# A change to a kernel

A Trainium2 kernel in raw Bass. Each change is traced through the code before it is run; then its result is given, and at the end why.

## The inputs

The reference program's inputs, by name, type and shape:

~~~text
x: float32 [6250, 64]
src: int32 [206250]
dst: int32 [206250]
edge_attr_16: float32 [206250, 16]
L0_gnn_We: float32 [2, 16, 64]
L0_gnn_be: float32 [2, 64]
L0_gnn_Wpre: float32 [2, 128, 64]
L0_gnn_bpre: float32 [2, 64]
L0_gnn_Wpost: float32 [2, 448, 64]
L0_gnn_bpost: float32 [2, 64]
L0_gnn_Wlin: float32 [2, 64, 64]
L0_gnn_blin: float32 [2, 64]
L0_gnn_gamma: float32 [2, 64]
L0_gnn_beta: float32 [2, 64]
~~~

## The kernel

This version passes the check below. Parts that the changes do not touch are left out, as marked.

~~~python
import concourse.bass as bass
from concourse import mybir
from contextlib import ExitStack
P = 128
# ... lines 5 to 12 stand in the diff
XSLOTS = 4
NT = -(-N // P)
NL = N - (NT - 1) * P
CHUNK = 625
NCH = E // CHUNK
ZROW = P * COLS
SW = 3 * F
NEG = GC * ED
CW = NEG + 2 * GC
BIG = 1.0e38
EPS = 1e-5
def gnn_program(nc, x, src, dst, ea, We, be, Wpre, bpre, Wpost, bpost, Wlin, blin, gamma, beta, out):
# ... lines 25 to 27 left out
    AX = mybir.AxisListType
# ... lines 29 to 31 left out
    with ctx:
        def sb(name, shape, dt=f32):
            return ctx.enter_context(nc.sbuf_tensor(name, shape, dt))
        def sem(name):
            return ctx.enter_context(nc.semaphore(name))
        comb = sb("comb", [P, NG, NEG + GC])
        src_all = sb("src_all", [P, COLS], i32)
        x_all = sb("x_all", [P, NT, F])
        o_all = sb("o_all", [P, NT, F])
        states = sb("states", [P, SLOTS, GC, SW])
        rows = sb("rows", [P, SLOTS * CHUNK])
        stage = sb("stage", [P, SLOTS, CW])
        idx = sb("idx", [P, SLOTS, GC], i32)
# ... lines 45 to 47 left out
        ident = sb("ident", [P, P])
# ... lines 49 to 85 left out
        before = sb("before", [P, 2, P])
        carryT = sb("carryT", [P, 2, P])
        s1 = sb("s1", [P, 4, NT])
        stat = sb("stat", [P, 4, F])
        t1 = sb("t1", [P, 2, F])
        flat = states[:, :, :, :].rearrange("p a b c -> p (a b c)")
        dst_i = flat[:, 0:COLS].bitcast(i32)
        dst_f = flat[:, COLS:2 * COLS]
        same = flat[:, 2 * COLS:3 * COLS]
        fst = flat[0:1, 3 * COLS:3 * COLS + NCH].bitcast(i32)
# ... lines 96 to 102 stand in the diff
        diag2 = tsb[:, 0, :].rearrange("p (a b) -> p a b", a=2)
        zrow = fixr[0:1, :]
        gath = rows[:, 0:SLOTS * GC * F].rearrange("p (s c) -> p s c", s=SLOTS)
        chunks = rows[:, :].bitcast(i32).rearrange("p (s c) -> p s c", s=SLOTS)
        agg = rows[:, 0:NSLOTS * SW].rearrange("p (s c) -> p s c", s=NSLOTS)
        nidx = idx[:, :, :].rearrange("p a b -> p (a b)")
        bcolw = before[0:F, :, :]
# ... lines 110 to 117 stand in the diff
        cidx_ready, chunk_counted, le_done = sem("cidx_ready"), sem("chunk_counted"), sem("le_done")
        chunk_got = [sem(f"chunk_got{s}") for s in range(SLOTS)]
        masks_ready = sem("masks_ready")
        w_col, w_t, w_tc, w_p, w_pc = sem("w_col"), sem("w_t"), sem("w_tc"), sem("w_p"), sem("w_pc")
        ends_ready, starts_ps = sem("ends_ready"), sem("starts_ps")
        onehot_ready, onehot_used = sem("onehot_ready"), sem("onehot_used")
        link_in, link_ps, logs_ready, logsum_ps = sem("link_in"), sem("link_ps"), sem("logs_ready"), sem("logsum_ps")
        x_ready, x_chunk, x_relu, x_scaled, pair_staged, pair_T, pair_Tc, pair_y, pair_yc = (sem(n) for n in (
            "x_ready", "x_chunk", "x_relu", "x_scaled", "pair_staged", "pair_T", "pair_Tc", "pair_y", "pair_yc"))
        y_stored = sem("y_stored")
        idx_staged, const_staged, ea_T, ea_Tc, h_ready, state_done = (sem(n) for n in (
            "idx_staged", "const_staged", "ea_T", "ea_Tc", "h_ready", "state_done"))
        got = [sem(f"got{s}") for s in range(SLOTS)]
        stored = [sem(f"stored{s}") for s in range(SLOTS)]
        tail_T, tail_used, carry_T, carry_back = sem("tail_T"), sem("tail_used"), sem("carry_T"), sem("carry_back")
        fix_got, fix_ready, fix_stored = sem("fix_got"), sem("fix_ready"), sem("fix_stored")
        nidx_staged, nx_staged, mean_ready, node_T, node_Tc, node_o, node_done = (sem(n) for n in (
            "nidx_staged", "nx_staged", "mean_ready", "node_T", "node_Tc", "node_o", "node_done"))
        agg_got = [sem(f"agg_got{s}") for s in range(NSLOTS)]
        mean_ps, sq_in, sq_ready, var_ps, var_in, std_ready = (sem(n) for n in (
            "mean_ps", "sq_in", "sq_ready", "var_ps", "var_in", "std_ready"))
        turn = sem("turn")
        res_ready, res_stored = sem("res_ready"), sem("res_stored")
        def linker(eng, s):
            n = [0]
            def link(ins):
                n[0] += 1
# ... lines 145 to 157 stand in the diff
            return isinstance(i, int)
        def is0(i):
            return known(i) and i == 0
        def ahead(i, s, k, slots, total):
            if known(i) and slots * i + s + k >= total:
                return None
# ... lines 164 to 171 stand in the diff
        def stage_pairs(eng, copy, l, before_put):
            def put(i, s):
                before_put(i, s)
                if known(i) and 2 * i + s == PAIRS:
                    copy(xp[:, s, 0:F], x_all[:, NT - 1, :]).then_inc(pair_staged, 1)
                else:
                    copy(xp[:, s, :], x_all[:, bass.ds(4 * i + 2 * s, 2), :].rearrange("p a b -> p (a b)")).then_inc(pair_staged, 1)
            def take(i, s):
                n = STEPS * l + s
                k = F if known(i) and 2 * i + s == PAIRS else P
                eng.wait_ge(pair_T, n + 1 + 2 * i)
                if l > 0 or not is0(i):
                    eng.wait_ge(pair_y, n - 1 + 2 * i)
                copy(tsb[0:k, s, 0:P], t_ps[0:k, s, 0:P]).then_inc(pair_Tc, 1)
# ... lines 186 to 189 left out
            def step(i, s):
                if ahead(i, s, 2, 2, STEPS):
                    put(*ahead(i, s, 2, 2, STEPS))
                if ahead(i, s, 1, 2, STEPS):
                    take(*ahead(i, s, 1, 2, STEPS))
# ... lines 195 to 197 left out
        def _(sp):
            sp.dma_start(fst[0:1, :], dst.rearrange("(c k) -> k c", k=CHUNK)[0:1, :], allow_slow_non_contiguous=True).then_inc(fst_in, 16)
            sp.wait_ge(pool_step, 4)
            cut = (P - 1) // 16 * 16
            def load_columns(tile, dram, s):
                v = dram[0:(P - 1) * COLS].rearrange("(p c) -> p c", c=COLS)
# ... lines 204 to 218 stand in the diff
                sp.dma_start(we[:, l, :], We[l, :, :]).then_inc(w_in, 16)
                sp.dma_start(bd1[0:F, l, 0:F], Wpre[l, 0:F, :]).then_inc(w_in, 16)
                sp.dma_start(bd1[F:2 * F, l, F:2 * F], Wpre[l, 0:F, :]).then_inc(w_in, 16)
                sp.dma_start(bcol[:, l, 0:1], be[l, :].rearrange("(f o) -> f o", o=1), allow_slow_non_contiguous=True).then_inc(w_in, 16)
# ... lines 223 to 246 stand in the diff
                for t0 in range(0, NT - 1, third):
                    sp.wait_ge(pair_yc, STEPS * l + (t0 + third) // 2)
                    sp.dma_start(y_dram[t0 * P:(t0 + third) * P, :].rearrange("(t p) f -> p t f", p=P),
                                 o_all[:, t0:t0 + third, :]).then_inc(y_stored, 16)
# ... lines 251 to 260 stand in the diff
            for k, (t0, t1_) in enumerate(norm_chunks):
                sp.wait_ge(res_ready, k + 1)
                if t1_ < NT:
                    sp.dma_start(out[t0 * P:t1_ * P, :].rearrange("(t p) f -> p t f", p=P), o_all[:, t0:t1_, :]).then_inc(res_stored, 16)
                else:
                    sp.dma_start(out[t0 * P:N, :], o_all[0:NL, t0, :]).then_inc(res_stored, 16)
            sp.wait_ge(res_stored, 16 * len(norm_chunks))
            sp.wait_ge(zero_in, 16)
            for s in range(SLOTS):
                sp.wait_ge(stored[s], 16 * uses(LAYERS, s, NG))
            sp.wait_ge(fix_stored, 16 * LAYERS)
        @block.gpsimd
        def _(pool):
            lg = LASTC // GC
# ... lines 275 to 286 left out
            link(pool.affine_select(out=ident[:, :], in_=ident[:, :], compare_op=ALU.not_equal, fill=1.0,
                               base=0, pattern=[[-1, P]], channel_multiplier=1))
            link(pool.affine_select(out=shiftm[:, :], in_=shiftm[:, :], compare_op=ALU.not_equal, fill=1.0,
                               base=-1, pattern=[[1, P]], channel_multiplier=-1))
            link(pool.affine_select(out=wrapm[:, :], in_=wrapm[:, :], compare_op=ALU.not_equal, fill=1.0,
                               base=1 - P, pattern=[[-1, P]], channel_multiplier=1))
            link(pool.affine_select(out=bdmask[:, :], in_=bdmask[:, :], compare_op=ALU.is_ge, fill=0.0,
# ... lines 294 to 300 stand in the diff
                if not is0(i):
                    pool.wait_ge(chunk_counted, SLOTS * (i - 1) + s + 1)
                pool.sem_inc(turn, 1)
# ... lines 304 to 309 stand in the diff
                    pool.wait_ge(chunk_counted, NT)
                else:
                    pool.wait_ge(node_T, 2 * NT * l)
                    pool.wait_ge(mean_ready, NT * l)
                def gather(i, s):
                    pool.wait_ge(idx_staged, NG * l + s + 1 + SLOTS * i)
# ... lines 316 to 322 stand in the diff
                for s in range(SLOTS):
                    pool.wait_ge(stored[s], 16 * uses(l + 1, s, NG))
                pool.wait_ge(zero_in, 16)
                pool.indirect_dma_start(fixr[:, :], None, st_dram,
                                        bass.IndirectOffsetOnAxis(ap=fix_i[:, 0:1], axis=0)).then_inc(fix_got, 16)
                pool.wait_ge(fix_ready, l + 1)
                pool.indirect_dma_start(st_dram, bass.IndirectOffsetOnAxis(ap=fix_i[:, 0:1], axis=0),
                                        fixr[:, :], None).then_inc(fix_stored, 16)
                pool.wait_ge(fix_stored, 16 * (l + 1))
                pool.wait_ge(h_ready, NG * (l + 1))
                def node_rows(i, s):
                    n = NT * l + s
                    pool.wait_ge(nidx_staged, n + 1 + NSLOTS * i)
                    if not is0(i):
                        pool.wait_ge(node_T, 2 * (n + 1) + 2 * NSLOTS * (i - 1))
                        pool.wait_ge(mean_ready, n + 1 + NSLOTS * (i - 1))
                    pool.sem_inc(turn, 1)
                    pool.indirect_dma_start(agg[:, s, :], None, st_dram,
                                            bass.IndirectOffsetOnAxis(ap=nidx[:, s:s + 1], axis=0)).then_inc(agg_got[s], 16)
                around(pool, NT, NSLOTS, node_rows, tail=0)
        @block.scalar
        def _(act):
            link = linker(act, act_step)
            def stage_chunk(i, s):
                act.wait_ge(le_done, SLOTS * i + s + 1)
                act.activation(idx[:, s, 0:1], le[:, bass.ds(SLOTS * i + s, 1)], ACT.Relu, bias=minus1[:, 0:1]).then_inc(cidx_ready, 1)
            def count(i, s):
                act.wait_ge(chunk_got[s], 16 * i + 16)
                t = SLOTS * i + s
                act.activation(chunks[:, s, :].bitcast(f32), chunks[:, s, :], ACT.Sign, bias=nidh[:, bass.ds(t, 1)],
                               scale=-1.0, accum_out=sg[:, bass.ds(t, 1)]).then_inc(chunk_counted, 1)
# ... lines 354 to 357 left out
            full, half = NT // SLOTS, NT // SLOTS // 2
# ... lines 359 to 366 left out
            act.activation(o_all[:, :, :], x_all[:, :, :], ACT.Square).then_inc(sq_ready, 1)
            act.wait_ge(var_in, 1)
            act.activation(s1[:, 2, :], s1[:, 1, :], ACT.Sqrt).then_inc(std_ready, 1)
            with act.Fori(half, full - 1) as i:
                for s in range(SLOTS):
                    chunk_step(i, s)
            for n in range((full - 1) * SLOTS, NT):
# ... lines 374 to 380 stand in the diff
                    act.activation(stage[:, s, NEG + GC:CW], comb[:, g, NEG:NEG + GC].rearrange("p o c -> p (o c)"),
                                   ACT.Copy, bias=-BIG, scale=BIG).then_inc(const_staged, 1)
                def take(i, s):
                    n = NG * l + s + SLOTS * i
# ... lines 385 to 387 left out
                    act.copy(eaT[:, s % 2, :], t_ps[:, s % 2, 0:P]).then_inc(ea_Tc, 1)
                for s in range(SLOTS):
                    stage_idx(0, s)
                    stage_const(0, s)
                take(0, 0)
                def step(i, s):
# ... lines 394 to 411 stand in the diff
                    stage_x(0, s)
                def step(i, s):
                    n = NT * l + s
                    act.wait_ge(node_T, 2 * n + 2 + 2 * NSLOTS * i)
                    if l > 0 or not is0(i) or s >= 2:
                        act.wait_ge(node_o, n - 1 + NSLOTS * i)
                    act.copy(tsb[:, s % 2, :], t_ps[:, s % 2, 0:2 * P]).then_inc(node_Tc, 1)
                    if ahead(i, s, XSLOTS, NSLOTS, NT):
                        stage_x(*ahead(i, s, XSLOTS, NSLOTS, NT))
                    if ahead(i, s, NSLOTS, NSLOTS, NT):
                        stage_idx(i + 1, s)
# ... lines 423 to 428 left out
            def norm(l):
                for k, (t0, t1_) in enumerate(norm_chunks):
                    act.wait_ge(sq_in, 1 + len(norm_chunks) * l + k + 1)
                    act.activation(x_all[:, t0:t1_, :], o_all[:, t0:t1_, :], ACT.Square).then_inc(sq_ready, 1)
                act.wait_ge(var_in, l + 2)
                act.activation(stat[:, 2, :], stat[:, 1, :], ACT.Sqrt).then_inc(std_ready, 1)
            def project(l):
                def relu(i, s):
# ... lines 437 to 439 left out
                    k = 1 if known(i) and CH * i == NT - 1 else CH
                    act.activation(x_all[:, bass.ds(CH * i, k), :], o_all[:, bass.ds(CH * i, k), :], ACT.Relu).then_inc(x_relu, 1)
                    act.wait_ge(x_relu, i + 1)
                    act.sem_inc(turn, 1)
# ... lines 444 to 452 stand in the diff
                    logs()
                nodes(l)
                norm(l)
                if l + 1 < LAYERS:
                    project(l + 1)
        @block.vector
        def _(dve):
# ... lines 460 to 471 stand in the diff
            link(dve.tensor_copy(nid[:, :], nidi[:, :]))
            dve.tensor_scalar(nidh[:, :], nid[:, :], 0.5, None, ALU.add)
            link(dve.tensor_copy(iorow[:, :], iorow_i[:, :]))
            dve.wait_ge(first_ready, 1)
            link(dve.tensor_copy(first_b[:, :], o_ps[:, 0, 0:NCH]))
            def le_step(i, s):
# ... lines 478 to 480 left out
                dve.tensor_scalar(o_ps[:, s % 2, 0:NCH], first_b[:, :], nid[:, bass.ds(t, 1)], None,
                                  ALU.is_le, ALU.add, accum_out=le[:, bass.ds(t, 1)]).then_inc(le_done, 1)
            around(dve, NT, SLOTS, le_step, tail=0)
            dve.wait_ge(x_loaded, 32)
# ... lines 485 to 497 stand in the diff
                    dve.wait_ge(w_p, 4 * l)
                dve.tensor_copy(bcolw[:, :, :], bcol[:, l, :].unsqueeze(2).broadcast_to([F, 2, P])).then_inc(w_col, 1)
                dve.wait_ge(w_t, 2 * l + 1)
                dve.tensor_copy(weT[:, :, :], h_ps[0:F, 0, 0:ED].unsqueeze(1).broadcast_to([F, GC, ED])).then_inc(w_tc, 1)
                dve.wait_ge(w_t, 2 * l + 2)
                dve.tensor_copy(wT[:, :, :], h_ps[0:F, 1, :].rearrange("p (a b) -> p a b", a=4)).then_inc(w_tc, 1)
                dve.wait_ge(w_p, 4 * l + 4)
                dve.tensor_tensor(bd[:, l, :].rearrange("p (j f) -> p j f", j=GC),
                                  h_ps[:, 2, 0:F].unsqueeze(1).broadcast_to([P, GC, F]),
                                  bdmask[:, :].unsqueeze(2).broadcast_to([P, GC, F]), ALU.mult)
# ... lines 508 to 513 stand in the diff
                dve.tensor_tensor(o_all[:, bass.ds(4 * i + 2 * s, k), :].rearrange("p a b -> p (a b)"), o_ps[:, s, 0:k * F],
                                  wide_rows[:, l, 0:k, :].rearrange("p a b -> p (a b)"), ALU.add).then_inc(pair_yc, 1)
            dve.wait_ge(x_ready, 1)
            dve.wait_ge(w_pc, LAYERS)
            first, pair_step = stage_pairs(dve, dve.tensor_copy, 0, lambda i, s: None)
            first()
            def first_y(i, s):
                pair_step(i, s)
                y_out(0, i, s)
            around(dve, STEPS, 2, first_y)
            dve.wait_ge(dst_in, 48)
# ... lines 525 to 532 stand in the diff
            link(dve.tensor_copy(small[:, 3:4], pidx_i[:, 0:1]))
            dve.tensor_scalar(small[:, 4:5], small[:, 3:4], float(COLS), -1.0, ALU.mult, ALU.add)
            link(dve.tensor_scalar(small[:, 12:13], small[:, 3:4], 1.0, None, ALU.min))
            link(dve.tensor_tensor(small[:, 5:6], small[:, 4:5], small[:, 2:3], ALU.add))
            link(dve.tensor_copy(fix_i[:, :], small[:, 5:6]))
            dve.memset(states[:, SLOTS - 1, GC - 1, :], 0.0).then_inc(link_in, 1)
# ... lines 539 to 545 left out
            dve.tensor_scalar(diag2[:, 1, :], ident[:, :], small[:, 11:12], None, ALU.mult).then_inc(link_in, 1)
# ... lines 547 to 553 left out
            dve.wait_ge(chunk_counted, NT)
# ... lines 555 to 557 left out
            dve.tensor_tensor(ends[:, :], ends[:, :], chrow[:, :], ALU.add).then_inc(ends_ready, 1)
# ... lines 559 to 571 left out
            def one_hot(i, s):
# ... lines 573 to 576 left out
                dve.tensor_scalar(oh[:, s % 2, P:P + NT], iorow[:, 0:NT], dhi[:, 0, bass.ds(t, 1)], None, ALU.is_equal).then_inc(onehot_ready, 1)
            around(dve, NT, SLOTS, one_hot, tail=0)
            def amplify():
                dve.wait_ge(logs_ready, 2)
                dve.wait_ge(logsum_ps, 1)
                link(dve.tensor_reduce(small[:, 13:14], o_ps[:, 1, 0:2], AX.X, ALU.add))
                link(dve.tensor_scalar(small[:, 14:15], small[:, 13:14], 1.0 / N, None, ALU.mult))
                link(dve.reciprocal(small[:, 15:16], small[:, 14:15]))
                link(dve.tensor_scalar(amp[:, :], amp[:, :], small[:, 15:16], None, ALU.mult))
            def edges(l):
                def step(i, s):
# ... lines 588 to 594 stand in the diff
                        last = states[:, s, c - 1, :] if c else states[:, (s - 1) % SLOTS, GC - 1, :]
                        h = h_ps[:, s, c * F:(c + 1) * F]
                        one = stage[:, s, NEG + c:NEG + c + 1]
                        neg = stage[:, s, NEG + GC + c:NEG + GC + c + 1]
                        for k, (mask, op0, op1) in enumerate(((neg, ALU.add, ALU.max), (neg, ALU.subtract, ALU.min),
                                                              (one, ALU.mult, ALU.add))):
                            dve.scalar_tensor_tensor(out=states[:, s, c, k * F:(k + 1) * F], in0=last[:, k * F:(k + 1) * F],
                                                     scalar=mask, in1=h, op0=op0, op1=op1).then_inc(state_done, 1)
# ... lines 603 to 608 left out
                dve.tensor_tensor_scan(carryT[0:F, 1, :], links[0:F, 1, :], before[0:F, 1, :], 0.0, ALU.mult, ALU.add).then_inc(carry_T, 1)
# ... lines 610 to 613 left out
                dve.tensor_tensor(fixr[:, 2 * F:SW], fixr[:, 2 * F:SW], t_ps[:, 1, 2 * F:SW], ALU.add).then_inc(fix_ready, 1)
            def nodes(l):
                def mean(i, s):
                    n = NT * l + s
                    dve.wait_ge(agg_got[s], 16 * uses(l, s, NT, NSLOTS) + 16 + 16 * i)
                    if l > 0 or not is0(i) or s >= XSLOTS:
                        dve.wait_ge(node_T, 2 * (n + 1 - XSLOTS) + 2 * NSLOTS * i)
                    dve.tensor_scalar(xp[:, s % XSLOTS, 0:F], agg[:, s, 2 * F:SW], rcnt[:, bass.ds(NSLOTS * i + s, 1)], None, ALU.mult).then_inc(mean_ready, 1)
                def output(i, s):
                    n = NT * l + s
                    t = NSLOTS * i + s
                    dve.wait_ge(node_o, n + 1 + NSLOTS * i)
                    dve.scalar_tensor_tensor(out=t1[:, s % 2, :], in0=o_ps[:, s % 2, F:2 * F], scalar=amp[:, bass.ds(t, 1)],
                                             in1=wide_rows[:, l, 2, :], op0=ALU.mult, op1=ALU.add).then_inc(node_done, 1)
# ... lines 628 to 637 stand in the diff
                link(dve.tensor_reduce(stat[:, 0, :], h_ps[:, 0, :].rearrange("p (a f) -> p f a", f=F), AX.X, ALU.add))
                link(dve.tensor_scalar(stat[:, 0, :], stat[:, 0, :], 1.0 / N, None, ALU.mult))
                def rows_of(ap, k):
                    return ap.unsqueeze(1).broadcast_to([P, k, F])
                for t0, t1_ in norm_chunks:
                    o = o_all[:, t0:t1_, :]
# ... lines 644 to 646 left out
                dve.tensor_scalar(stat[:, 1, :], stat[:, 1, :], 1.0 / N, EPS, ALU.mult, ALU.add).then_inc(var_in, 1)
                dve.wait_ge(std_ready, l + 2)
                link(dve.reciprocal(stat[:, 3, :], stat[:, 2, :]))
                link(dve.tensor_tensor(stat[:, 3, :], stat[:, 3, :], wide_rows[:, l, 3, :], ALU.mult))
                if last:
                    dve.wait_ge(x_loaded, 64)
                    for t0, t1_ in norm_chunks:
# ... lines 654 to 656 left out
                        dve.scalar_tensor_tensor(out=o, in0=o, scalar=0.0, in1=x_all[:, t0:t1_, :],
                                                 op0=ALU.max, op1=ALU.add).then_inc(res_ready, 1)
                    return
                def scale(i):
                    k = 1 if known(i) and CH * i == NT - 1 else CH
                    o = o_all[:, bass.ds(CH * i, k), :]
                    dve.tensor_tensor(o, o, rows_of(stat[:, 3, :], k), ALU.mult).then_inc(x_scaled, 1)
                    dve.wait_ge(x_scaled, i + 1)
                    dve.tensor_tensor(o, o, rows_of(wide_rows[:, l, 4, :], k), ALU.add).then_inc(x_chunk, 1)
                def step(i, s):
                    if s == 0 and not (known(i) and CH * (i + 2) >= NT):
                        scale(i + 2)
                    y_out(l + 1, i, s)
# ... lines 670 to 672 left out
            for l in range(LAYERS):
# ... lines 674 to 677 left out
                norm(l, l + 1 == LAYERS)
        @block.tensor
        def _(pe):
            pe.wait_ge(first_bc, 2)
# ... lines 682 to 696 stand in the diff
                for k in range(4):
                    m = pe.matmul(h_ps[:, 3, k * F:(k + 1) * F], wT[:, k, :], w64[:, l, 1, :], start=True, stop=True)
                m.then_inc(w_p, 1)
                pe.wait_ge(w_col, l + 1)
                for k, j in enumerate((0, 0, 1)):
                    to = h_ps[:, 2, (k + 1) * F:(k + 2) * F]
# ... lines 703 to 705 left out
                pe.matmul(h_ps[:, 3, 4 * F:6 * F], ones[0:1, :], brow[0:1, l, 2:4, :].rearrange("p a b -> p (a b)"), start=True, stop=True).then_inc(w_p, 1)
            def project(l):
                def turn(i, s):
# ... lines 709 to 712 left out
                    if known(i) and 2 * i + s == PAIRS:
                        pe.transpose(t_ps[0:F, s, 0:P], xp[:, s, 0:F], ident[:, :]).then_inc(pair_T, 1)
                    else:
                        pe.transpose(t_ps[:, s, 0:P], xp[:, s, :], ident[:, :]).then_inc(pair_T, 1)
                def step(i, s):
                    n = STEPS * l + s
                    if ahead(i, s, 1, 2, STEPS):
                        turn(*ahead(i, s, 1, 2, STEPS))
                    pe.wait_ge(pair_Tc, n + 1 + 2 * i)
                    if not is0(i) or l:
                        pe.wait_ge(pair_yc, n - 1 + 2 * i)
                    k = F if known(i) and 2 * i + s == PAIRS else P
                    pe.matmul(o_ps[:, s, 0:k], tsb[0:k, s, 0:P], bd1[0:k, l, 0:k], start=True, stop=True).then_inc(pair_y, 1)
                turn(0, 0)
                around(pe, STEPS, 2, step)
            pe.wait_ge(w_pc, LAYERS)
# ... lines 729 to 738 left out
            def hist(i, s):
# ... lines 740 to 742 left out
                last = isinstance(i, int) and t == NT - 1
# ... lines 744 to 751 left out
            def edges(l):
                def turn(i, s):
# ... lines 754 to 757 left out
                    pe.transpose(t_ps[:, s % 2, 0:P], stage[:, s, 0:NEG], ident[:, :]).then_inc(ea_T, 1)
                turn(0, 0)
                def step(i, s):
                    if ahead(i, s, 1, SLOTS, NG):
                        turn(*ahead(i, s, 1, SLOTS, NG))
                    pe.wait_ge(ea_Tc, NG * l + s + 1 + SLOTS * i)
                    if not is0(i) or l:
# ... lines 765 to 776 stand in the diff
                pe.transpose(t_ps[0:F, 0, P:2 * P], tail[:, P:SW], ident[:, :]).then_inc(tail_T, 1)
                pe.wait_ge(carry_T, l + 1)
                pe.transpose(t_ps[:, 1, 0:P], carryT[:, 0, :], ident[:, :]).then_inc(carry_back, 1)
                pe.transpose(t_ps[:, 1, P:P + F], carryT[0:F, 1, :], ident[0:F, 0:F]).then_inc(carry_back, 1)
            def sum_tiles(bank, tile, t0, start):
                if known(t0) and t0 == NT - 1:
                    return pe.matmul(h_ps[:, bank, 0:F], ones[0:NL, :], tile[0:NL, NT - 1, :], start=start, stop=True)
                return pe.matmul(h_ps[:, bank, :], ones[:, :], tile[:, bass.ds(t0, 8), :].rearrange("p a b -> p (a b)"), start=start, stop=False)
            def nodes(l):
                def turn(i, s):
                    n = NT * l + s
                    pe.wait_ge(mean_ready, n + 1 + NSLOTS * i)
                    pe.wait_ge(nx_staged, n + 1 + NSLOTS * i)
                    if not is0(i) or l or s >= 2:
                        pe.wait_ge(node_Tc, n - 1 + NSLOTS * i)
                    if is0(i) and s < 2:
                        pe.wait_ge(fix_ready, l + 1)
                    pe.transpose(t_ps[:, s % 2, 0:P], agg[:, s, 0:P], ident[:, :]).then_inc(node_T, 1)
                    pe.transpose(t_ps[:, s % 2, P:2 * P], xp[:, s % XSLOTS, :], ident[:, :]).then_inc(node_T, 1)
                def step(i, s):
                    n = NT * l + s
                    if ahead(i, s, 1, NSLOTS, NT):
                        turn(*ahead(i, s, 1, NSLOTS, NT))
                    pe.wait_ge(node_Tc, n + 1 + NSLOTS * i)
                    if not is0(i) or l or s >= 2:
                        pe.wait_ge(node_done, 2 * n - 2 + 2 * NSLOTS * i)
                    pe.matmul(o_ps[:, s % 2, 0:P], tsb[:, s % 2, 0:P], rw[:, l, 0:2, :].rearrange("p a b -> p (a b)"), start=True, stop=False)
                    pe.matmul(o_ps[:, s % 2, 0:P], tsb[:, s % 2, P:2 * P], rw[:, l, 2:4, :].rearrange("p a b -> p (a b)"), start=False, stop=True).then_inc(node_o, 1)
                    if s == 3 and not is0(i):
                        pe.wait_ge(node_done, 2 * NT * l + 2 * NSLOTS * i)
                        sum_tiles(0, o_all, NSLOTS * (i - 1), known(i) and i == 1)
# ... lines 808 to 811 left out
                sum_tiles(0, o_all, NT - 1, False).then_inc(mean_ps, 1)
            def squares(l):
                for k, (t0, t1_) in enumerate(norm_chunks):
                    pe.wait_ge(sq_ready, 1 + len(norm_chunks) * l + k + 1)
# ... lines 816 to 842 left out
~~~

## The check

Each version is built for the chip and then run in the instruction-level simulator with its race detector on. The run must end, and the outputs must be finite and agree with the reference within bounds. A version can fail by a data race, a semaphore race, a deadlock, NaN or inf, wrong values, a read of memory that it has not written, or a refusal by the build. The simulator fills memory that was never written with NaN and refuses most reads of bytes that still belong to an earlier tile. The race detector takes semaphore waits and drains, with what follows from them, as order. Queue order serves between TensorE's matmuls and transposes, except in the row-tile case below; on another engine it does not order a compute instruction's write after an earlier compute instruction's read, whatever the distance. It also counts as data races, when nothing orders them, two engines on one PSUM bank and 32-partition quadrant, reads included; two matmuls from different row tiles of one tiling mode into one bank and quadrant; and two Pool instructions in which different Q7 cores both read or both write the same 16 partitions, the cores being counted from each operand's start partition. A wait on an engine's compute instruction covers its earlier compute instructions. Most reads of SBUF or PSUM bytes last written under another tensor's name are refused, padding included.

## Change 1, to the kernel above

~~~diff
--- before.py
+++ after.py
@@ -5,8 +5,9 @@
 N, F, ED, LAYERS = 6250, 64, 16, 2
 E = 206250
 GC = 8
-COLS = -(-E // (P * GC)) * GC
-NG = COLS // GC
+COLS = -(-E // P)
+NG = -(-COLS // GC)
+LASTG = COLS - (NG - 1) * GC
 LASTC = E - (P - 1) * COLS
 SLOTS = 4
 NSLOTS = 8
@@ -96,7 +97,7 @@
         fstf = flat[0:1, 3 * COLS + NCH:3 * COLS + 2 * NCH]
         first_b = flat[:, 3 * COLS + 2 * NCH:3 * COLS + 3 * NCH]
         early = stage[:, :, :].rearrange("p a b -> p (a b)")
-        wn = early[:, 0:4 * F].rearrange("p (a b) -> p a b", a=4)
+        wn = early[:, 0:LAYERS * 4 * F].rearrange("p (l a b) -> p l a b", l=LAYERS, a=4)
         iorow = carryT[:, 0, 0:P // 2].bitcast(mybir.dt.bfloat16)
         iorow_i = carryT[:, 1, :].bitcast(i32)
         wT = tsb[0:F, :, :].rearrange("p a b -> p (a b)").rearrange("p (a b) -> p a b", a=4)
@@ -110,8 +111,9 @@
         h_ps = ctx.enter_context(nc.psum_tensor("h_ps", [P, 4, 512], f32))
         t_ps = ctx.enter_context(nc.psum_tensor("t_ps", [P, 2, 512], f32))
         o_ps = ctx.enter_context(nc.psum_tensor("o_ps", [P, 2, 512], f32))
-        dst_in, src_in, ea_in, x_loaded, w_in, fst_in = (sem(n) for n in (
-            "dst_in", "src_in", "ea_in", "x_loaded", "w_in", "fst_in"))
+        dst_in, src_in, x_loaded, w_in, fst_in = (sem(n) for n in (
+            "dst_in", "src_in", "x_loaded", "w_in", "fst_in"))
+        ea_in = [sem(f"ea_in{k}") for k in range(3)]
         zero_in, wpost_in = sem("zero_in"), sem("wpost_in")
         act_step, dve_step, pool_step = sem("act_step"), sem("dve_step"), sem("pool_step")
         first_bc, first_ready = sem("first_bc"), sem("first_ready")
@@ -145,13 +147,17 @@
                 ins.then_inc(s, 1)
                 eng.wait_ge(s, n[0])
             return link
-        def around(eng, total, slots, step, head=1, tail=1):
+        def around(eng, total, slots, step, head=1, tail=1, between={}):
             full = total // slots
             for n in range(head * slots):
                 step(n // slots, n % slots)
-            with eng.Fori(head, full - tail) as i:
-                for s in range(slots):
-                    step(i, s)
+            cuts = [head, *sorted(between), full - tail]
+            for i0, i1 in zip(cuts, cuts[1:]):
+                if i0 in between:
+                    between[i0]()
+                with eng.Fori(i0, i1) as i:
+                    for s in range(slots):
+                        step(i, s)
             for n in range((full - tail) * slots, total):
                 step(n // slots, n % slots)
         def known(i):
@@ -164,8 +170,19 @@
             return i + (s + k) // slots, (s + k) % slots
         def uses(layer, s, total, slots=SLOTS):
             return layer * len(range(s, total, slots))
+        def ea_loads(piece):
+            g0, g1 = ea_pieces[piece]
+            return 16 * sum((min(g1, c // GC) > g0) + (min(g1, c // GC) < g1 and c % GC > 0) for c in (COLS, COLS, LASTC))
+        def columns(i, s):
+            return LASTG if known(i) and SLOTS * i + s == NG - 1 else GC
+        def rows_got(l, s, i):
+            short = GC - LASTG if s == (NG - 1) % SLOTS else 0
+            return 16 * (GC * uses(l, s, NG) - short * l + (columns(i, s) - GC) + GC) + 16 * GC * i
+        def states_after(l, i, s):
+            return 3 * (COLS * l + GC * s + columns(i, s)) + 3 * GC * SLOTS * i
         PAIRS = NT // 2
         STEPS = PAIRS + 1
+        ea_pieces = [(0, 64), (64, 128), (128, NG)]
         norm_chunks = [(t, min(t + 8, NT)) for t in range(0, NT, 8)]
         CH = 4
         assert NT == 2 * PAIRS + 1 and NT % NSLOTS == 1 and NCH * CHUNK == E
@@ -204,15 +221,21 @@
                 sp.dma_start(tile[0:cut, :], v[0:cut, :]).then_inc(s, 16)
                 sp.dma_start(tile[cut:P - 1, :], v[cut:P - 1, :]).then_inc(s, 16)
                 sp.dma_start(tile[P - 1:P, 0:LASTC], dram[(P - 1) * COLS:E].rearrange("(p c) -> p c", p=1)).then_inc(s, 16)
-            body = ea[0:(P - 1) * COLS, :].rearrange("(p g c) k -> p g (c k)", g=NG, c=GC)
-            def load_ea(g0, g1):
-                sp.dma_start(comb[0:cut, g0:g1, 0:NEG], body[0:cut, g0:g1, :]).then_inc(ea_in, 16)
-                sp.dma_start(comb[cut:P - 1, g0:g1, 0:NEG], body[cut:P - 1, g0:g1, :]).then_inc(ea_in, 16)
+            body = ea[0:(P - 1) * COLS, :].rearrange("(p c) k -> p (c k)", c=COLS)
+            last = ea[(P - 1) * COLS:E, :].rearrange("(p c) k -> p (c k)", p=1)
+            def load_ea(piece):
+                g0, g1 = ea_pieces[piece]
+                for p0, p1, v, cols in ((0, cut, body, COLS), (cut, P - 1, body, COLS), (P - 1, P, last, LASTC)):
+                    q0 = 0 if v is body else P - 1
+                    gf = min(g1, cols // GC)
+                    if gf > g0:
+                        sp.dma_start(comb[p0:p1, g0:gf, 0:NEG],
+                                     v[p0 - q0:p1 - q0, g0 * NEG:gf * NEG].rearrange("p (g c) -> p g c", c=NEG)).then_inc(ea_in[piece], 16)
+                    if gf < g1 and cols % GC:
+                        sp.dma_start(comb[p0:p1, gf, 0:cols % GC * ED],
+                                     v[p0 - q0:p1 - q0, gf * NEG:cols * ED]).then_inc(ea_in[piece], 16)
             sp.dma_start(o_all[:, 0:NT - 1, :], x[0:(NT - 1) * P, :].rearrange("(t p) f -> p t f", p=P)).then_inc(x_loaded, 16)
             sp.dma_start(o_all[0:NL, NT - 1, :], x[(NT - 1) * P:N, :]).then_inc(x_loaded, 16)
-            load_columns(dst_i, dst, dst_in)
-            lg, lc = LASTC // GC, LASTC % GC
-            load_ea(0, lg // 2)
             for l in range(LAYERS):
                 sp.dma_start(w64[:, l, 0, :], Wpre[l, F:2 * F, :]).then_inc(w_in, 16)
                 sp.dma_start(w64[:, l, 1, :], Wlin[l, :, :]).then_inc(w_in, 16)
@@ -223,24 +246,16 @@
                 sp.dma_start(bcol[:, l, 1:2], bpost[l, :].rearrange("(f o) -> f o", o=1), allow_slow_non_contiguous=True).then_inc(w_in, 16)
                 for k, b in enumerate((bpre, blin, gamma, beta)):
                     sp.dma_start(brow[0:1, l, k, :], b[l:l + 1, :]).then_inc(w_in, 16)
-            sp.wait_ge(dve_step, 1)
+            sp.wait_ge(dve_step, 2)
             for l in range(LAYERS):
-                if l:
-                    sp.wait_ge(w_t, 2 * l)
                 for half, slot, part in ((0, 0, 3), (1, 0, 2), (0, 1, 6), (1, 1, 5), (0, 2, 1), (1, 2, 0), (0, 3, 4)):
-                    sp.dma_start(wn[half * F:(half + 1) * F, slot, :],
+                    sp.dma_start(wn[half * F:(half + 1) * F, l, slot, :],
                                  Wpost[l, part * F:(part + 1) * F, :]).then_inc(wpost_in, 16)
+            load_columns(dst_i, dst, dst_in)
             load_columns(src_all, src, src_in)
-            load_ea(lg // 2, lg)
-            sp.wait_ge(pool_step, 17)
-            last = ea[(P - 1) * COLS:E, :]
-            sp.dma_start(comb[P - 1:P, 0:lg, 0:NEG],
-                         last[0:lg * GC, :].rearrange("(p g c) k -> p g (c k)", p=1, c=GC)).then_inc(ea_in, 16)
-            if lc:
-                sp.dma_start(comb[P - 1:P, lg, 0:lc * ED],
-                             last[lg * GC:, :].rearrange("(p c) k -> p (c k)", p=1)).then_inc(ea_in, 16)
-            load_ea(lg, NG)
             sp.dma_start(st_dram[ZROW:ZROW + 1, :], zrow[0:1, :]).then_inc(zero_in, 16)
+            sp.wait_ge(chunk_counted, NT)
+            load_ea(0)
             st_v = st_dram[0:ZROW, :].rearrange("(p c) w -> p c w", c=COLS)
             for l in range(LAYERS):
                 third = (NT - 1) // 3
@@ -251,10 +266,13 @@
                 sp.wait_ge(pair_yc, STEPS * (l + 1))
                 sp.dma_start(y_dram[(NT - 1) * P:N, :], o_all[0:NL, NT - 1, :]).then_inc(y_stored, 16)
                 def store(i, s):
-                    sp.wait_ge(state_done, 3 * GC * (NG * l + s + 1) + 3 * GC * SLOTS * i)
-                    c0 = GC * SLOTS * i + GC * s
-                    sp.dma_start(st_v[:, bass.ds(c0, GC), :], states[:, s, :, :]).then_inc(stored[s], 16)
-                around(sp, NG, SLOTS, store, tail=0)
+                    sp.wait_ge(state_done, states_after(l, i, s))
+                    c0, k = GC * SLOTS * i + GC * s, columns(i, s)
+                    sp.dma_start(st_v[:, bass.ds(c0, k), :], states[:, s, 0:k, :]).then_inc(stored[s], 16)
+                if l == 0:
+                    sp.wait_ge(pool_step, 18)
+                around(sp, NG, SLOTS, store, tail=0,
+                       between={} if l else {2: lambda: load_ea(1), 9: lambda: load_ea(2)})
             sp.wait_ge(var_ps, LAYERS)
             sp.dma_start(x_all[:, 0:NT - 1, :], x[0:(NT - 1) * P, :].rearrange("(t p) f -> p t f", p=P)).then_inc(x_loaded, 16)
             sp.dma_start(x_all[0:NL, NT - 1, :], x[(NT - 1) * P:N, :]).then_inc(x_loaded, 16)
@@ -294,7 +312,7 @@
                                base=0, pattern=[[-ED, GC]], channel_multiplier=1))
             link(pool.affine_select(out=bdmask[:, :], in_=bdmask[:, :], compare_op=ALU.is_ge, fill=0.0,
                                base=ED - 1, pattern=[[ED, GC]], channel_multiplier=-1))
-            link(pool.memset(comb[96:P, LASTC // GC:NG, 0:NEG], 0.0))
+            link(pool.memset(comb[:, NG - 1, :], 0.0))
             dst_ch = dst.rearrange("(c k) -> c k", k=CHUNK)
             def chunk(i, s):
                 pool.wait_ge(cidx_ready, SLOTS * i + s + 1)
@@ -304,6 +322,7 @@
                 pool.indirect_dma_start(chunks[:, s, :], None, dst_ch,
                                         bass.IndirectOffsetOnAxis(ap=idx[:, s, 0:1], axis=0)).then_inc(chunk_got[s], 16)
             around(pool, NT, SLOTS, chunk, tail=0)
+            link(pool.memset(comb[96:P, LASTC // GC:NG - 1, 0:NEG], 0.0))
             for l in range(LAYERS):
                 pool.wait_ge(y_stored, 64 * (l + 1))
                 if l == 0:
@@ -316,7 +335,7 @@
                     if not is0(i):
                         pool.wait_ge(h_ready, NG * l + s + 1 + SLOTS * (i - 1))
                     pool.sem_inc(turn, 1)
-                    for c in range(GC):
+                    for c in range(columns(i, s)):
                         pool.indirect_dma_start(gath[:, s, c * F:(c + 1) * F], None, y_dram,
                                                 bass.IndirectOffsetOnAxis(ap=idx[:, s, c:c + 1], axis=0)).then_inc(got[s], 16)
                 around(pool, NG, SLOTS, gather, tail=0)
@@ -374,7 +393,8 @@
                 chunk_step(n // SLOTS, n % SLOTS)
             def edges(l):
                 def stage_idx(i, s):
-                    act.copy(idx[:, s, :], src_all[:, bass.ds(GC * SLOTS * i + GC * s, GC)]).then_inc(idx_staged, 1)
+                    k = columns(i, s)
+                    act.copy(idx[:, s, 0:k], src_all[:, bass.ds(GC * SLOTS * i + GC * s, k)]).then_inc(idx_staged, 1)
                 def stage_const(i, s):
                     g = bass.ds(SLOTS * i + s, 1)
                     act.copy(stage[:, s, 0:NEG + GC], comb[:, g, :].rearrange("p o c -> p (o c)"))
@@ -394,18 +414,20 @@
                     if ahead(i, s, 1, SLOTS, NG):
                         take(*ahead(i, s, 1, SLOTS, NG))
                     if ahead(i, s, SLOTS, SLOTS, NG):
-                        act.wait_ge(got[s], 16 * GC * (uses(l, s, NG) + 1) + 16 * GC * i)
+                        act.wait_ge(got[s], rows_got(l, s, i))
                         stage_idx(i + 1, s)
-                        act.wait_ge(state_done, 3 * GC * (NG * l + s + 1) + 3 * GC * SLOTS * i)
+                        act.wait_ge(state_done, states_after(l, i, s))
                         stage_const(i + 1, s)
-                around(act, NG, SLOTS, step)
+                around(act, NG, SLOTS, step, between={} if l else {
+                    g0 // SLOTS - 1: (lambda k: lambda: act.wait_ge(ea_in[k], ea_loads(k)))(k)
+                    for k, (g0, _) in enumerate(ea_pieces) if k})
             def nodes(l):
                 def stage_idx(i, s):
                     act.copy(nidx[:, s:s + 1], end_i[:, bass.ds(NSLOTS * i + s, 1)]).then_inc(nidx_staged, 1)
                 def stage_x(i, s):
                     act.copy(xp[:, s % XSLOTS, F:2 * F], x_all[:, bass.ds(NSLOTS * i + s, 1), :].rearrange("p o c -> p (o c)")).then_inc(nx_staged, 1)
                 for s in range(SLOTS):
-                    act.wait_ge(got[s], 16 * GC * uses(l + 1, s, NG))
+                    act.wait_ge(got[s], rows_got(l, s, (NG - 1 - s) // SLOTS))
                 for s in range(NSLOTS):
                     stage_idx(0, s)
                 for s in range(XSLOTS):
@@ -444,9 +466,9 @@
                 first, step = stage_pairs(act, act.copy, l, relu)
                 first()
                 around(act, STEPS, 2, step)
-            act.wait_ge(masks_ready, 1)
+            act.wait_ge(masks_ready, 1 + (LASTG < GC))
             act.wait_ge(src_in, 48)
-            act.wait_ge(ea_in, 16 * (6 + 1 + (1 if LASTC % GC else 0)))
+            act.wait_ge(ea_in[0], ea_loads(0))
             for l in range(LAYERS):
                 edges(l)
                 if l == 0:
@@ -460,12 +482,10 @@
             link = linker(dve, dve_step)
             def wide(ap):
                 return ap.unsqueeze(2).broadcast_to([P, NT, F])
-            def over_nodes(ap):
-                return ap.unsqueeze(1).broadcast_to([P, NT, F])
             dve.memset(ones[:, :], 1.0).then_inc(first_bc, 1)
             dve.memset(minus1[:, :], -1.0)
             dve.memset(zrow[:, :], 0.0)
-            link(dve.memset(wn[:, 3, :], 0.0))
+            link(dve.memset(wn[:, :, 3, :], 0.0))
             dve.wait_ge(fst_in, 16)
             dve.tensor_copy(fstf[0:1, :], fst[0:1, :]).then_inc(first_bc, 1)
             dve.wait_ge(pool_step, 16)
@@ -485,13 +505,6 @@
             link(dve.tensor_reduce(s1[:, 0, :], o_all[:, :, :], AX.X, ALU.add))
             link(dve.tensor_scalar(s1[:, 0, :], s1[:, 0, :], 1.0 / F, None, ALU.mult))
             dve.tensor_tensor(x_all[:, :, :], o_all[:, :, :], wide(s1[:, 0, :]), ALU.subtract).then_inc(sq_in, 1)
-            dve.wait_ge(sq_ready, 1)
-            link(dve.tensor_reduce(s1[:, 1, :], o_all[:, :, :], AX.X, ALU.add))
-            dve.tensor_scalar(s1[:, 1, :], s1[:, 1, :], 1.0 / F, EPS, ALU.mult, ALU.add).then_inc(var_in, 1)
-            dve.wait_ge(std_ready, 1)
-            link(dve.reciprocal(s1[:, 3, :], s1[:, 2, :]))
-            link(dve.tensor_tensor(x_all[:, :, :], x_all[:, :, :], wide(s1[:, 3, :]), ALU.mult))
-            dve.tensor_scalar(x_all[:, :, :], x_all[:, :, :], 0.0, None, ALU.max).then_inc(x_ready, 1)
             for l in range(LAYERS):
                 dve.wait_ge(w_in, 16 * 11 * LAYERS)
                 if l:
@@ -508,6 +521,13 @@
                 dve.tensor_copy(rw[:, l, :, :], h_ps[:, 3, 0:4 * F].rearrange("p (a b) -> p a b", a=4))
                 dve.tensor_copy(wide_rows[:, l, 0:3, :], h_ps[:, 2, F:4 * F].rearrange("p (a b) -> p a b", a=3))
                 dve.tensor_copy(wide_rows[:, l, 3:5, :], h_ps[:, 3, 4 * F:6 * F].rearrange("p (a b) -> p a b", a=2)).then_inc(w_pc, 1)
+            dve.wait_ge(sq_ready, 1)
+            link(dve.tensor_reduce(s1[:, 1, :], o_all[:, :, :], AX.X, ALU.add))
+            dve.tensor_scalar(s1[:, 1, :], s1[:, 1, :], 1.0 / F, EPS, ALU.mult, ALU.add).then_inc(var_in, 1)
+            dve.wait_ge(std_ready, 1)
+            link(dve.reciprocal(s1[:, 3, :], s1[:, 2, :]))
+            link(dve.tensor_tensor(x_all[:, :, :], x_all[:, :, :], wide(s1[:, 3, :]), ALU.mult))
+            dve.tensor_scalar(x_all[:, :, :], x_all[:, :, :], 0.0, None, ALU.max).then_inc(x_ready, 1)
             def y_out(l, i, s):
                 dve.wait_ge(pair_y, STEPS * l + s + 1 + 2 * i)
                 k = 1 if known(i) and 2 * i + s == PAIRS else 2
@@ -525,8 +545,10 @@
             link(dve.tensor_copy(dst_f[:, :], dst_i[:, :]))
             dve.memset(same[:, 0:1], 0.0)
             link(dve.tensor_tensor(same[:, 1:COLS], dst_f[:, 1:COLS], dst_f[:, 0:COLS - 1], ALU.is_equal))
-            same_g = same.rearrange("p (g c) -> p g c", c=GC)
-            dve.tensor_copy(comb[:, :, NEG:NEG + GC], same_g).then_inc(masks_ready, 1)
+            gf = COLS // GC
+            dve.tensor_copy(comb[:, 0:gf, NEG:NEG + GC], same[:, 0:gf * GC].rearrange("p (g c) -> p g c", c=GC)).then_inc(masks_ready, 1)
+            if gf < NG:
+                dve.tensor_copy(comb[:, gf, NEG:NEG + LASTG], same[:, gf * GC:COLS]).then_inc(masks_ready, 1)
             dve.tensor_copy(small[:, 0:1], dst_f[:, 0:1])
             link(dve.tensor_copy(small[:, 1:2], dst_f[:, COLS - 1:COLS]))
             link(dve.tensor_scalar(same, dst_f, small[:, 0:1], None, ALU.is_equal, ALU.add, accum_out=small[:, 2:3]))
@@ -588,7 +610,7 @@
                     dve.wait_ge(h_ready, NG * l + s + 1 + SLOTS * i)
                     if l > 0 or not is0(i):
                         dve.wait_ge(stored[s], 16 * uses(l, s, NG) + 16 * i)
-                    for c in range(GC):
+                    for c in range(columns(i, s)):
                         n = 3 * (COLS * l + GC * s + c)
                         if l > 0 or not is0(i) or s or c:
                             dve.wait_ge(state_done, n + 3 * GC * SLOTS * i)
@@ -628,10 +650,11 @@
                     dve.wait_ge(node_done, 2 * n + 1 + 2 * NSLOTS * i)
                     dve.tensor_tensor(o_all[:, bass.ds(t, 1), :].rearrange("p o c -> p (o c)"), o_ps[:, s % 2, 0:F], t1[:, s % 2, :], ALU.add).then_inc(node_done, 1)
                 def step(i, s):
-                    if ahead(i, s, 1, NSLOTS, NT):
-                        mean(*ahead(i, s, 1, NSLOTS, NT))
+                    if ahead(i, s, 2, NSLOTS, NT):
+                        mean(*ahead(i, s, 2, NSLOTS, NT))
                     output(i, s)
                 mean(0, 0)
+                mean(0, 1)
                 around(dve, NT, NSLOTS, step)
             def norm(l, last):
                 dve.wait_ge(mean_ps, l + 1)
@@ -682,15 +705,15 @@
             pe.matmul(o_ps[:, 0, 0:NCH], ones[0:1, :], fstf[0:1, :], start=True, stop=True).then_inc(first_ready, 1)
             pe.wait_ge(pool_step, 16)
             small_loads, row_loads = 11 * LAYERS, 7
-            pe.wait_ge(dve_step, 1)
+            pe.wait_ge(dve_step, 2)
             for l in range(LAYERS):
                 pe.wait_ge(w_in, 16 * small_loads)
-                pe.wait_ge(wpost_in, 16 * row_loads * (l + 1))
+                pe.wait_ge(wpost_in, 16 * row_loads * LAYERS)
                 if l:
                     pe.wait_ge(w_pc, l)
                 pe.transpose(h_ps[0:F, 0, 0:ED], we[:, l, :], ident[0:ED, 0:ED]).then_inc(w_t, 1)
                 for k in range(4):
-                    t = pe.transpose(h_ps[0:F, 1, k * P:(k + 1) * P], wn[:, k, :], ident[:, :])
+                    t = pe.transpose(h_ps[0:F, 1, k * P:(k + 1) * P], wn[:, l, k, :], ident[:, :])
                 t.then_inc(w_t, 1)
                 pe.wait_ge(w_tc, 2 * l + 2)
                 pe.matmul(h_ps[:, 2, 0:F], weT[:, :, :].rearrange("p a b -> p (a b)"), w64[:, l, 0, :], start=True, stop=True).then_inc(w_p, 1)
@@ -765,12 +788,12 @@
                         if is0(i):
                             pe.wait_ge(state_done, 3 * COLS * l)
                         else:
-                            pe.wait_ge(state_done, 3 * GC * (NG * l + s + 1) + 3 * GC * SLOTS * (i - 1))
+                            pe.wait_ge(state_done, 3 * (COLS * l + GC * (s + 1)) + 3 * GC * SLOTS * (i - 1))
                     pe.matmul(h_ps[:, s, :], eaT[:, s % 2, :], bd[:, l, :], start=True, stop=False)
-                    pe.wait_ge(got[s], 16 * GC * (uses(l, s, NG) + 1) + 16 * GC * i)
+                    pe.wait_ge(got[s], rows_got(l, s, i))
                     pe.matmul(h_ps[:, s, :], ident[:, :], gath[:, s, :], start=False, stop=True).then_inc(h_ready, 1)
                 around(pe, NG, SLOTS, step)
-                tail = states[:, (NG - 1) % SLOTS, GC - 1, :]
+                tail = states[:, (NG - 1) % SLOTS, LASTG - 1, :]
                 pe.wait_ge(state_done, 3 * COLS * (l + 1))
                 pe.wait_ge(ea_Tc, NG * (l + 1))
                 pe.transpose(t_ps[:, 0, 0:P], tail[:, 0:P], ident[:, :]).then_inc(tail_T, 1)
~~~

### Trace

1. The diff in order.
- Constants: COLS = ceil(206250/128) = 1612, NG = ceil(1612/8) = 202, LASTG = 4, LASTC = 206250 − 127·1612 = 1526.
- `wn` holds both layers in `stage`. `ea_in` becomes three semaphores.
- `around` gains `between`. New helpers are `ea_loads`, `columns`, `rows_got` and `states_after`.
- SP: `load_ea` works by piece, `Wpost` loads come at once, the dst load comes later, stores vary in width.
- Pool: memset of comb group 201 first, a second memset after the chunks, shorter last gather.
- ACT: short `stage_idx`, new `got`, `state_done`, `ea_in` and `masks_ready` waits.
- DVE: first normalisation moved after the weights, masks in two copies, `mean` two tiles ahead.
- PE: `dve_step` 2, all of `wpost_in`, new `wn` and tail indices, new h_ps reuse and `got` waits.

2. Do the aliases fit? `flat` has 4·8·192 = 6144 words. It needs 3·1612 + 3·330 = 5826, and `memset(states[:, SLOTS - 1, GC - 1, :], 0.0)` covers 5952 to 6143, clear of that. `wn` takes 512 words of `stage`'s 4·144 = 576. `stage` is first rewritten by ACT after `masks_ready`, which DVE raises after its `w_t` waits, so after PE's last `wn` transpose. Both fit.

3. Can `dve_step` 2 hang? The first link is `link(dve.memset(wn[:, :, 3, :], 0.0))` and the second is the `nid` copy, behind `fst_in` and `pool_step` 16. SP issues the fst load first, and Pool's setup needs nothing later from SP. SP and PE therefore pass. The wait at 2 covers the `wn` and `zrow` memsets too, since a wait on an engine's compute instruction covers its earlier compute instructions.

4. Can `sp.wait_ge(chunk_counted, NT)` form a cycle? ACT stops midway for `var_in`, now raised after DVE's weight loop. That loop needs `w_in`, `wpost_in` and PE. SP has issued all 22 small loads and 14 row loads before the wait. PE waits for 16·7·2 = 224 increments, exactly those. x was loaded earlier. No leg returns to SP.

5. Does the moved block break a hazard? The weight loop uses weight buffers, bcolw, weT, wT and h_ps; the block uses s1, x_all and o_all. `sq_ready` and `std_ready` still precede their reads, and the later `dve.wait_ge(x_ready, 1)` remains. The weights' `dve.wait_ge(w_pc, LAYERS)` remains too.

6. Are all ea bytes written once and in order? Piece 0 makes three loads: `ea_loads(0)` = 48. Piece 2 for the body has gf = min(202, 201) = 201, so groups 128 to 200, then 4·16 = 64 words in group 201, source 25728 to 25792 = 1612·16. Partition 127 has gf = 190, then 96 words in group 190, source 24320 to 24416 = 1526·16. That is six loads, and the formula gives 2 + 2 + 2, so 96. Each piece has its own semaphore, waited at its total, which avoids the mixing of in-flight completions that the Trainium skill's DMA page warns of.

7. The padding: the group 201 memset is link 17 and the one over partitions 96 to 127, groups 190 to 200, is link 18. SP waits `pool_step` 18 before piece 2. Partition 127's columns past 1526 are thus zero. The two memsets start at partitions 0 and 96, so different cores serve one partition range, but the link waits between them.

8. Is DVE's mask write to `comb[:, gf, NEG:NEG + LASTG]` ordered after link 17? DVE itself waits only for 16. Pool waits for its own 17 before any chunk gather. ACT's `count` waits `chunk_got`, and the printed `Fori(half, full - 1)` after the Sqrt shows earlier chunks precede the Square. DVE waits `sq_ready` before the masks. The chain closes it; the exact ACT lines 354 to 366 are left out. Columns 132 to 135 stay zero.

9. The `same` buffer is read by two mask copies and later overwritten. Between them `link(dve.tensor_copy(small[:, 1:2], ...))` waits, covering both reads. ACT waits `masks_ready` 2, which is both copies.

10. When does ACT read each piece? Its cuts are 1, 15, 31, 49. Trip 14 stages groups 60 to 63; the wait on piece 1 precedes trip 15, which stages 64. Trip 31 stages 128 after piece 2. SP's cuts are 1, 2, 9, 50, so both loads go out long before. The lambda binds k by argument.

11. Counts for the short group (i = 50, s = 1). `rows_got(0,1,50)` = 16·4 + 128·50 = 6464 = 16·(50·8 + 4). Layer 1 starts from 16·(8·51 − 4) = 6464. `states_after(0,50,1)` = 3·12 + 4800 = 4836 = 3·1612. A middle trip, i = 20, s = 2: 3·24 + 1920 = 1992, which is 83 groups of 24. The loops end at i = 49 or earlier, so `columns` meets group 201 only as a known integer. In `nodes`, (201 − s)//4 gives 50, 50, 49, 49, correct.

12. Does PE read unwritten words at group 201? It multiplies all of `gath[:, 1, :]`, whose columns 4 to 7 hold rows from group 197, finite and already waited for. DVE reads only c < 4. `tail` = states[:, 1, 3, :] is the last state, behind `state_done` 3·1612. The h_ps reuse wait, 3·(COLS·l + 8(s+1)) + 96(i−1), names a full group each time.

13. Store of group 201: c0 = 1608, k = 4, inside 1612. Gather and `stage_idx` use the same four columns. `stored` still rises 16 per use.

14. Can `mean` two ahead overwrite xp or hang? Tile t waits for `node_T` of t − 4, the former user of its slot. At DVE step k, mean(k+2) needs tile k − 2 transposed, done in PE step k − 3, which needs only output k − 5. Pool's `agg` has eight slots, and its reuse waits name tile t − 8. PE's sum at tile 8i + 3 needs outputs through 8i − 1, which need mean 8i + 1 and transposes through 8i − 1; these are issued. No cycle.

15. Lines 275 to 286, which fill dst and src padding, are left out; only `lg = LASTC // GC` before them is printed, now 190. Nothing printed shows a fault. The riskiest access is DVE's mask write into group 201 against Pool's memset, closed by the `chunk_got` to `sq_ready` chain. The forecast is a pass.

Verdict before the run: it passes the check (chance of passing: 82 in 100).

### Result

The version passed the check.

## Why change 1 passed

A near version failed with a semaphore race:

~~~text
SemaphoreRace: PE (I-5096) waits for semaphore $109 wpost_in >= 112, which can be met by SP (I-79) (incremented it to 16), SP (I-80) (incremented it to 32), SP (I-81) (incremented it to 48), SP (I-82) (incremented it to 64), SP (I-83) (incremented it to 80), SP (I-84) (incremented it to 96), SP (I-85) (incremented it to 112) and also by SP (I-83) (incremented it to 80), SP (I-84) (incremented it to 96), SP (I-85) (incremented it to 112), SP (I-86) (incremented it to 128), SP (I-87) (incremented it to 144), SP (I-88) (incremented it to 160), SP (I-89) (incremented it to 176): on hardware the wait may pass after either.
~~~

From that version to this one:

~~~diff
--- before.py
+++ after.py
@@ -483,6 +483,4 @@
             def wide(ap):
                 return ap.unsqueeze(2).broadcast_to([P, NT, F])
-            def over_nodes(ap):
-                return ap.unsqueeze(1).broadcast_to([P, NT, F])
             dve.memset(ones[:, :], 1.0).then_inc(first_bc, 1)
             dve.memset(minus1[:, :], -1.0)
@@ -708,8 +706,8 @@
             pe.wait_ge(pool_step, 16)
             small_loads, row_loads = 11 * LAYERS, 7
-            pe.wait_ge(dve_step, 1)
+            pe.wait_ge(dve_step, 2)
             for l in range(LAYERS):
                 pe.wait_ge(w_in, 16 * small_loads)
-                pe.wait_ge(wpost_in, 16 * row_loads * (l + 1))
+                pe.wait_ge(wpost_in, 16 * row_loads * LAYERS)
                 if l:
                     pe.wait_ge(w_pc, l)
~~~

The easiest place to break was the weight-load count. The earlier kernel put `sp.wait_ge(w_t, 2 * l)` between the layers' `Wpost` loads, so only layer 0's seven could be in flight when PE waited for 112. The change removes that wait: `wn` holds both layers and SP issues all fourteen loads, each adding 16 to `wpost_in`.

The near version kept `pe.wait_ge(wpost_in, 16 * row_loads * (l + 1))`, which is 112 at layer 0. Its message shows PE (I-5096) satisfied by SP I-79 to I-85 or by I-83 to I-89. By the printed load order the second set would leave I-79 to I-82, likely layer 0's slots 0 and 1, not counted before PE transposes `wn`.

This version waits for `16 * row_loads * LAYERS` = 224, the sum of all fourteen, so no subset can meet it. The deciding rule behind the message: a DMA load's increment that a wait does not count must be ordered after the wait or after the increments that the wait counts. The Trainium skill's DMA page agrees for the chip: transfers in flight that share a semaphore can fill the count before an earlier one has landed. `w_in` was already waited at its full 352. The same hunk also raises `dve_step` from 1 to 2; no run isolates that edit.

The trace in hindsight. Step 4 decided it: PE waits for "exactly those" 224 increments. It used the count against deadlock and did not ask whether a smaller count could be met by mixed layers; step 6 raised that mixing only for `ea_in`.

Step 14's "needs only output k − 5" holds for the whole of PE step k−3, but the transpose alone needs less. PE's step k−3 issues the transpose of tile k−2 before its own `node_done` wait; the preceding step k−4 waits for 2k−10, outputs through k−6. The no-cycle conclusion stands.

Step 8 rested partly on left-out ACT lines, and step 3's claim about Pool's setup on left-out Pool lines. The pass settles in simulation the doubts about deadlock, the group 201 mask write and the padding that step 15 left open.

To carry over. When a change removes the wait that separated two batches of DMA loads counted on one semaphore, check that every wait on it counts each load that is ordered neither after the wait nor after the loads that the wait counts.
